# A change to a kernel

A Trainium2 kernel in raw Bass. Each change is traced through the code before it is run; then its result is given, and at the end why.

## The inputs

From the reference program:

~~~python
kernel_name = 'mk_prb_d1_jaxref_r8_1775c2'
~~~

The reference program's inputs, by name, type and shape:

~~~text
L0_attn_hidden_states: float32 [8, 256, 128]
L0_attn_Wq: float32 [128, 128]
L0_attn_Wf: float32 [128, 128]
L0_attn_Wi: float32 [128, 128]
L0_attn_g_weight: float32 [128]
L0_attn_Wo: float32 [128, 128]
L0_ffn_centroids: float32 [8, 128]
L0_ffn_Wp: float32 [128, 128]
L0_ffn_bp: float32 [128]
L0_ffn_W1: float32 [8, 128, 512]
L0_ffn_b1: float32 [8, 512]
L0_ffn_W2: float32 [8, 512, 128]
L0_ffn_b2: float32 [8, 128]
~~~

## The kernel

This version passes the check below. Parts that the changes do not touch are left out, as marked.

~~~python
from contextlib import ExitStack
import numpy as np
import concourse.bass as bass
from concourse import mybir
F32 = mybir.dt.float32
F32R = mybir.dt.float32r
BF16 = mybir.dt.bfloat16
I32 = mybir.dt.int32
U32 = mybir.dt.uint32
ALU = mybir.AluOpType
ACT = mybir.ActivationFunctionType
AX = mybir.AxisListType
P = 128
# ... lines 14 to 29 left out
):
    BATCH, T, D = x_in.shape
    H = 8
    DK = D // H
    E, _, F = w1_in.shape
    N = BATCH * T
    NB = N // P
    GB = 2
    G = BATCH // GB
    GT = GB * T
    BPG = GT // P
    TOPK = 2
    PAIRS = TOPK * NB
    TILES = (N * TOPK + E * (P - 1)) // P
    FC = F // P
    BANK = 512
    TP = T + 2
    QUAD = 4
    QUADS = DK // QUAD
    STEPS = G * DK
    LN_EPS = RMS_EPS = 1e-5
    MAX_NORM, BALL_EPS, NORM_CAP = 0.95, 1e-7, 0.99
    ARG_MIN = float(np.float32(1.0) + np.float32(BALL_EPS))
# ... lines 53 to 59 stand in the diff
    assert D == P and GB == 2 and GT == BANK and F == BANK and TILES == 39 and DK * H == D and N & (N - 1) == 0
    STATES = 6
    PRODUCTS = 2 * QUAD
    W1S = 4
    TURNS = 2
    XRS = 6
    XTS = 3
# ... lines 67 to 79 stand in the diff
        def sb(name, shape, dt=F32):
# ... lines 81 to 92 stand in the diff
        xn_t = sb("xn_t", [P, BATCH, T + 3])
        stats = sb("stats", [P, NB, 6])
        mean_var = sb("mean_var", [P, NB, 2])
        var = sb("var", [P, NB])
        rstd = sb("rstd", [P, NB])
# ... lines 98 to 100 left out
        wf = sb("wf", [P, D])
        wi = sb("wi", [P, D])
# ... lines 103 to 109 stand in the diff
        gw = sb("gw", [P, 1])
        w1 = [sb(f"w1_{i}", [P, F]) for i in range(W1S)]
# ... lines 112 to 132 stand in the diff
        tile_row = sb("tile_row", [1, TILES])
        not_first = sb("not_first", [P, E, NB])
        first_slot = sb("first_slot", [P, TILES, PAIRS], BF16)
        pair_no = sb("pair_no", [P, PAIRS], BF16)
        token_no = sb("token_no", [P, 1])
        q_t = sb("q_t", [P, G, GT])
# ... lines 139 to 149 stand in the diff
        o_sq = sb("o_sq", [P, GT])
        att = sb("att", [P, GT])
        rms = sb("rms", [P, 3, BPG])
        cent = sb("cent", [E, D])
        cent_sq = sb("cent_sq", [E, D])
        cent_p = sb("cent_p", [E, D])
# ... lines 156 to 162 stand in the diff
        xnorm = sb("xnorm", [P, NB])
        r_tok = [sb(f"r_tok{i}", [P, NB]) for i in range(8)]
# ... lines 165 to 170 stand in the diff
        u_c = sb("u_c", [P, TOPK, NB])
        weight = sb("weight", [P, TOPK, NB])
# ... lines 173 to 177 left out
        of_slot = sb("of_slot", [P, TOPK, NB, E])
# ... lines 179 to 198 left out
        lane_no = halves_of_y[:, 0:P * PAIRS].rearrange("p (a k) -> p a k", k=PAIRS)
# ... lines 200 to 204 left out
        s_w = sem("s_w")
        s_b1in = sem("s_b1in")
        s_b2in = sem("s_b2in")
        s_wo = sem("s_wo")
        s_w2 = sem("s_w2")
        s_const = sem("s_const")
        s_spread = sem("s_spread")
        s_neg = sem("s_neg")
        s_dve = sem("s_dve")
        s_xr = sem("s_xr")
        s_xt = sem("s_xt")
        s_wpp = sem("s_wpp")
        s_wpc = sem("s_wpc")
# ... lines 218 to 221 left out
        s_cn = sem("s_cn")
        s_cvp = sem("s_cvp")
# ... lines 224 to 230 stand in the diff
        s_xtp = sem("s_xtp")
        s_xnt = sem("s_xnt")
        s_proj = sem("s_proj")
        s_taken = sem("s_taken")
        s_dvp = sem("s_dvp")
# ... lines 236 to 245 stand in the diff
        s_route = sem("s_route")
        s_rank = sem("s_rank")
# ... lines 248 to 254 left out
        s_weight = sem("s_weight")
        s_diag = sem("s_diag")
        s_vb = sem("s_vb")
        s_scan = sem("s_scan")
# ... lines 259 to 287 left out
        def in_quads(a):
            return a.rearrange("p (c q h) -> p c q h", c=QUAD, h=H)
        def by_quad(a):
            return a.rearrange("p (h q c) -> p c q h", h=H, c=QUAD)
        def tiles_of(g):
            return slice(g * BPG, (g + 1) * BPG)
        def batches_of(g):
            return slice(g * GB, (g + 1) * GB)
# ... lines 296 to 305 stand in the diff
            return xn_t[:, batches_of(g), 2:T + 2]
        def taken(kind, g):
            return 1 + [k for k, (a, b, _) in enumerate(PROJ) if (a, b) == (kind, g)][0]
# ... lines 309 to 330 left out
        made = {}
        block = ctx.enter_context(nc.Block())
        @block.gpsimd
        def _(pool):
            V = nc.gpsimd
            count = [0]
            def link(ins, name=None):
                count[0] += 1
                ins.then_inc(s_const, 1)
                pool.wait_ge(s_const, count[0])
                if name:
                    made[name] = count[0]
            link(V.memset(ones[:], 1.0), "ones")
            link(V.memset(ident[:], 0.0))
# ... lines 345 to 354 stand in the diff
            link(V.iota(iota_e8[:], [[1, E]], base=E, channel_multiplier=0, allow_small_or_imprecise_dtypes=True))
# ... lines 356 to 370 stand in the diff
            link(V.affine_select(out=head_of[:], in_=head_of[:], compare_op=ALU.is_ge,
                                 fill=0.0, base=DK - 1, pattern=[[DK, H]], channel_multiplier=-1))
            link(V.tensor_copy(head_ones[:].rearrange("p (r h) -> p r h", h=H),
                               head_of[:].unsqueeze(1).to_broadcast([P, DK, H])), "head_ones")
# ... lines 375 to 386 stand in the diff
                V.indirect_dma_start(
                    out=xs[t % XRS][:], out_offset=None, in_=xn_dram,
                    in_offset=bass.IndirectOffsetOnAxis(ap=source[:, t:t + 1], axis=0)).then_inc(s_xs[t % XRS], 16)
# ... lines 390 to 430 left out
        def _(sp):
            for g in range(G):
                sp.dma_start(x_sb[:, tiles_of(g), :], x_rows[:, tiles_of(g), :]).then_inc(s_x[g], 16)
            sp.dma_start(wi[:], wi_in).then_inc(s_w, 16)
            sp.dma_start(wf[:], wf_in).then_inc(s_w, 16)
            sp.dma_start(wq[:], wq_in).then_inc(s_w, 16)
# ... lines 437 to 450 stand in the diff
            owner = None
            for t in range(TILES):
                if t % EACH_LOAD == 0:
                    owner = expert_registers(sp, "w1_of", t, min(t + EACH_LOAD, TILES))
                if t >= W1S:
                    sp.wait_ge(s_l1, t - W1S + 1)
                load_w1(t, owner[t % EACH_LOAD])
            for u in range(YBS):
                sp.wait_ge(s_ys[u], 16 * len(range(u, TILES, YBS)))
            ys_rows = ys_dram.rearrange("(k n p) d -> p k n d", k=TOPK, p=P)
            for g in (0, 2, 1, 3):
                for k in range(TOPK):
                    sp.dma_start(y_rows[:, k, tiles_of(g), :], ys_rows[:, k, tiles_of(g), :]).then_inc(s_yg[g], 16)
            for g in range(len(BY_PE), G):
                sp.wait_ge(s_last, g - len(BY_PE) + 1)
                sp.dma_start(out_rows[:, tiles_of(g), :], acc[:, tiles_of(g), :]).then_inc(s_out, 16)
            sp.wait_ge(s_out, 16 * (G - len(BY_PE)))
            sp.wait_ge(s_out_a, 16 * len(BY_PE))
        @block.scalar
        def _(act):
            A = nc.scalar
            act.dma_start(wp[:], wp_in).then_inc(s_wp, 16)
            act.dma_start(cent[:], cent_in).then_inc(s_cent, 16)
            act.dma_start(bp, bp_in.rearrange("(p o) -> p o", o=1)).then_inc(s_wp, 16)
# ... lines 475 to 514 stand in the diff
                last.then_inc(s_xn, 1)
            def channel_major(g):
                act.wait_ge(s_xtp, g + 1)
                A.copy(channels(g), bank[g % 2][:].rearrange("p (b t) -> p b t", b=GB)).then_inc(s_xnt, 1)
            def take(kind, g):
                k = taken(kind, g) - 1
                b = PROJ[k][2]
                act.wait_ge(s_proj, k + 1)
                rows = bank[b][:].rearrange("p (b t) -> p b t", b=GB)
                if kind == "i":
                    A.copy(v_t[:, g, :], bank[b][:]).then_inc(s_taken, 1)
                elif kind == "f":
                    A.activation(gate[:, batches_of(g), 1:T + 1], rows, ACT.Sigmoid).then_inc(s_taken, 1)
                elif kind == "q":
# ... lines 529 to 541 stand in the diff
                low_part(g)
                take("i", g)
# ... lines 544 to 546 left out
            act.wait_ge(s_const, made["edges"])
# ... lines 548 to 554 left out
            channel_major(3)
# ... lines 556 to 563 stand in the diff
            low_part(3)
# ... lines 565 to 574 stand in the diff
                    act.wait_ge(s_l1, t - XTS + 1)
                A.copy(xs_t[t % XTS][:], turned_rows[t % TURNS]).then_inc(s_xst, 1)
            def gelu(t, e):
# ... lines 578 to 580 left out
                for c in range(FC):
                    last = A.activation(hg[t % HGS][:, c * P:(c + 1) * P], bank[6 + t % 2][:, c * P:(c + 1) * P], ACT.Gelu,
                                        bias=b1[:, bass.ds(e, 1), c:c + 1].rearrange("p o c -> p (o c)"))
                last.then_inc(s_hg, 1)
# ... lines 585 to 626 left out
            for g in BY_PE:
                act.wait_ge(s_ysum, g + 1)
                A.copy(acc[:, tiles_of(g), :].rearrange("p n d -> p (n d)"), bank[6 + g][:]).then_inc(s_fin, 1)
# ... lines 630 to 632 left out
        def _(pe):
            M = nc.tensor
            pe.wait_ge(s_const, made["ones"])
            for _ in range(WARM):
                M.matmul(bank[6][:, 0:P], ones[:], ones[:], start=True, stop=True)
# ... lines 638 to 691 stand in the diff
                    last = M.transpose(bank[g % 2][:, j * P:(j + 1) * P], xn[:, g * BPG + j, :], ident[:])
                last.then_inc(s_xtp, 1)
            weights_of = {"i": wi_q, "f": wf, "q": wq}
            def project(kind, g):
                k = taken(kind, g) - 1
                b = PROJ[k][2]
                pe.wait_ge(s_taken, last_in_bank(k))
                if kind == "s":
                    pe.wait_ge(s_taken, taken("q", g))
                    M.matmul(bank[b][:], head_ones[:], q_t[:, g, :], start=True, stop=True).then_inc(s_proj, 1)
                else:
                    M.matmul(bank[b][:], weights_of[kind][:], following(g) if kind == "i" else channels(g), start=True, stop=True).then_inc(s_proj, 1)
            def of_step(i, b):
                return bank[2 * i + b][:, BANK - TP:BANK] if b == 0 else bank[2 * i + b][:, 0:TP]
            def values_differences(g):
                pe.wait_ge(s_xnt, g + 1)
                if g >= 1:
                    pe.wait_ge(s_dvl, g)
                for b in range(GB):
                    rows = xn_t[:, g * GB + b, :]
                    M.matmul(of_step(1, b), wi_q[:], rows[:, 0:TP], start=True, stop=False)
                    last = M.matmul(of_step(1, b), wi_neg[:], rows[:, 1:TP + 1], start=False, stop=True)
                last.then_inc(s_dvp, 1)
# ... lines 715 to 721 stand in the diff
                project("f", g)
                less_high_part(g)
# ... lines 724 to 731 stand in the diff
            turn_group(2)
# ... lines 733 to 738 left out
            pe.wait_ge(s_const, made["routing"])
            taken_by = chosen[:].rearrange("p n e -> p (n e)")
            M.matmul(bank[7][:, 0:NB * E], before[:], taken_by, start=True, stop=True)
            M.matmul(bank[7][:, NB * E:2 * NB * E], ones[:], taken_by, start=True, stop=True).then_inc(s_rank, 1)
            pe.wait_ge(s_b1in, 16)
            pe.wait_ge(s_const, made["gwo"])
            pe.wait_ge(s_taken, taken("i", 2))
            M.transpose(bank[6][:, 0:E * FC], b1_rows[:], ident[0:E * FC, 0:E * FC])
            M.matmul(bank[6][:, P:P + D], turn_q[:], gwo[:], start=True, stop=True).then_inc(s_b1g, 1)
            less_high_part(3)
            project("i", 3)
            for g in range(G):
# ... lines 751 to 766 stand in the diff
                if q == 0 and g > 0:
                    pe.wait_ge(s_att_sb, g)
                for c in range(QUAD):
                    n = k * QUAD + c
                    pe.wait_ge(*multiplied(n))
                    last = M.matmul(bank[4][32 * c:32 * (c + 1), :], gather[:, q, :], qstate[:, n % PRODUCTS, :],
                                    start=(q == 0), stop=(q == QUADS - 1), tile_position=(0, 32 * c))
                last.then_inc(s_red, 1)
            def output(g):
                pe.wait_ge(s_ot, g + 1)
                for j in range(BPG):
                    last = M.matmul(bank[4][:, j * D:(j + 1) * D], o_t[:, j * P:(j + 1) * P], gwo_q[:], start=True, stop=True)
                last.then_inc(s_att, 1)
            def norms(g, ps):
                pe.wait_ge(s_osq, g + 1)
                for j in range(BPG):
# ... lines 783 to 789 stand in the diff
            pe.wait_ge(s_told_d, 1)
            for h in range(TOPK):
                pe.wait_ge(s_lane, h + 1)
# ... lines 793 to 801 stand in the diff
                    pe.wait_ge(s_yb, max(t - 3, 0))
                pe.wait_ge(s_xs[t % XRS], 16 * (t // XRS + 1))
                M.transpose(turned_rows[t % TURNS], xs[t % XRS][:], ident[:]).then_inc(s_tr, 1)
            def first_layer(t, c):
# ... lines 806 to 810 left out
                ins = M.matmul(bank[6 + t % 2][:, c * P:(c + 1) * P], w1[t % W1S][:, c * P:(c + 1) * P],
                               xs_t[t % XTS][:], start=True, stop=True)
                if c == FC - 1:
                    ins.then_inc(s_l1, 1)
            def second_layer(t, e, c):
                if c == 0:
# ... lines 817 to 826 stand in the diff
            def unit(u):
                s, part = u // PER_TILE, u % PER_TILE
                if part < FC:
# ... lines 830 to 838 left out
            pe.wait_ge(s_const, made["gather"])
            for n in range(STEPS):
                if n + 2 < STEPS:
                    spread_v(n + 2)
                if n == FIRST_STEP:
                    pe.wait_ge(s_taken, len(PROJ))
# ... lines 845 to 851 stand in the diff
                half = (begin + end) // 2
# ... lines 853 to 865 left out
            for g in BY_PE:
                pe.wait_ge(s_acc, g + 1)
                pe.wait_ge(s_yg[g], 16 * TOPK)
                for j in range(BPG):
                    n = g * BPG + j
                    M.matmul(bank[6 + g][:, j * D:(j + 1) * D], ident[:], acc[:, n, :], start=True, stop=False)
                    for k in range(TOPK):
                        last = M.matmul(bank[6 + g][:, j * D:(j + 1) * D], weigh[:, k, n, :], y_rows[:, k, n, :],
# ... lines 874 to 876 left out
        def _(dve):
            V = nc.vector
            chain = [0]
            def settled(ins):
                chain[0] += 1
                ins.then_inc(s_dve, 1)
                return chain[0]
            def link(ins):
                dve.wait_ge(s_dve, settled(ins))
# ... lines 886 to 892 left out
            def centroids():
# ... lines 894 to 896 left out
                dve.wait_ge(s_dve, n)
                n = settled(V.tensor_reduce(cent_s[:, 0:1], cent_sq[:], AX.X, ALU.add))
                yield
                dve.wait_ge(s_dve, n)
                for ins in rsqrt(cent_s[:, 2:3], cent_s[:, 0:1], cent_s[:, 1:2]):
                    n = settled(ins)
                    yield
                    dve.wait_ge(s_dve, n)
                n = settled(V.tensor_scalar(cent_s[:, 3:4], cent_s[:, 2:3], MAX_NORM, 1.0, ALU.mult, ALU.min))
                yield
                dve.wait_ge(s_dve, n)
# ... lines 908 to 916 stand in the diff
                dve.wait_ge(s_dve, n)
                n = settled(V.tensor_scalar(c_n2[:], c_sum[:, 0:E], NORM_CAP, None, ALU.min))
                yield
                dve.wait_ge(s_dve, n)
                V.tensor_scalar(c_om[:], c_n2[:], -1.0, 1.0, ALU.mult, ALU.add).then_inc(s_cn, 1)
# ... lines 922 to 927 left out
            def aggregate(first, last):
                for n in range(first * BPG, last * BPG):
                    ins = V.bn_aggr(mean_var[:, n, :], stats[:, n, :])
# ... lines 931 to 939 left out
            dve.wait_ge(s_dve, n)
# ... lines 941 to 945 left out
            dve.wait_ge(s_dve, n)
            n = settled(V.tensor_scalar(var[:], mean_var[:, :, 1], LN_EPS, None, ALU.add))
            dve.wait_ge(s_dve, n)
# ... lines 949 to 955 stand in the diff
            for _ in sums:
                pass
            def tok(a):
# ... lines 959 to 974 stand in the diff
            link(V.tensor_scalar(xnorm[:], r_tok[5][:], c_sum[:, E:E + 1], 0.0, ALU.add, ALU.max))
            for ins in rsqrt(r_tok[1][:], xnorm[:], r_tok[2][:]):
                link(ins)
# ... lines 978 to 1002 left out
            def weights():
# ... lines 1004 to 1018 left out
                dve.wait_ge(s_dve, n)
                n = settled(V.reciprocal(u_a[:, 1, :], u_b[:, 1, :]))
                yield
                dve.wait_ge(s_dve, n)
                n = settled(V.tensor_tensor(r_tok[0][:], u_b[:, 0, :], u_a[:, 1, :], ALU.mult))
                yield
                dve.wait_ge(s_dve, n)
                n = settled(V.tensor_scalar(r_tok[1][:], r_tok[0][:], 1.0, None, ALU.add))
                yield
                dve.wait_ge(s_dve, n)
                n = settled(V.reciprocal(weight[:, 0, :], r_tok[1][:]))
# ... lines 1030 to 1035 stand in the diff
                next(of_tokens)
            rank = bank[7][:, 0:NB * E].rearrange("p (n e) -> p e n", e=E)
# ... lines 1038 to 1068 left out
            V.tensor_scalar(own[:, 0:TILES], own_s[:], float(E - 1), None, ALU.min).then_inc(s_own, 1)
# ... lines 1070 to 1074 left out
            def scan(n):
                g = n // DK
# ... lines 1077 to 1088 stand in the diff
                dve.wait_ge(s_scan, n + 1)
                dve.wait_ge(s_taken, taken("q", g))
                if n >= PRODUCTS:
                    dve.wait_ge(s_red, n // QUAD - 1)
                V.tensor_tensor(qstate[:, n % PRODUCTS, :].rearrange("p (b t) -> p b t", b=GB), state[n % STATES][:, :, 1:T + 1],
                                q_t[:, g, :].rearrange("p (b t) -> p b t", b=GB), ALU.mult).then_inc(s_qs, 1)
            def add_up(g):
                dve.wait_ge(s_red, (g + 1) * QUADS)
# ... lines 1097 to 1101 left out
            def finish(g):
# ... lines 1103 to 1115 left out
                for j in range(BPG):
                    n = g * BPG + j
                    ins = V.scalar_tensor_tensor(out=acc[:, n, :], in0=(att if g < G - 1 else bank[4])[:, j * D:(j + 1) * D],
# ... lines 1119 to 1148 left out
            for g in range(len(BY_PE), G):
                dve.wait_ge(s_yg[g], 16 * TOPK)
                for k in range(TOPK):
                    for n in range(g * BPG, (g + 1) * BPG):
                        ins = V.scalar_tensor_tensor(out=acc[:, n, :], in0=y_rows[:, k, n, :], scalar=weight[:, k, n:n + 1],
# ... lines 1154 to 1175 left out
~~~

## The check

Each version is built for the chip and then run in the instruction-level simulator with its race detector on. The run must end, and the outputs must be finite and agree with the reference within bounds. A version can fail by a data race, a semaphore race, a deadlock, NaN or inf, wrong values, a read of memory that it has not written, or a refusal by the build. The simulator fills memory that was never written with NaN and refuses most reads of bytes that still belong to an earlier tile. The race detector takes semaphore waits and drains, with what follows from them, as order. Queue order serves between TensorE's matmuls and transposes, except in the row-tile case below; on another engine it does not order a compute instruction's write after an earlier compute instruction's read, whatever the distance. It also counts as data races, when nothing orders them, two engines on one PSUM bank and 32-partition quadrant, reads included; two matmuls from different row tiles of one tiling mode into one bank and quadrant; and two Pool instructions in which different Q7 cores both read or both write the same 16 partitions, the cores being counted from each operand's start partition. A wait on an engine's compute instruction covers its earlier compute instructions. Most reads of SBUF or PSUM bytes last written under another tensor's name are refused, padding included.

## Change 1, to the kernel above

~~~diff
--- before.py
+++ after.py
@@ -53,7 +53,7 @@
     FAR = 1e30
     RSQRT_GUESS = float(0x5F3759DF)
     NEWTON = 3
-    WARM = 20
+    WARM = 8
     QSCALE = float(DK) ** -0.5
     ROWS_OUT = TOPK * N
     SH = P.bit_length() - 1
@@ -67,13 +67,14 @@
     HGS = 3
     YBS = 4
     PER_TILE = 2 * FC + 1
-    PER_STEP = 6
+    PER_STEP = 7
     FIRST_STEP = 2
     UNITS = (TILES + 1) * PER_TILE
-    ON_POOL = tuple(n for n in range(5, STEPS) if n % 5 == 0)
+    ON_POOL = tuple(n for n in range(6, STEPS) if n % 7 in (0, 3, 5))
     VALUES_AT = (4, 8, 12, 19)
     DIAGONALS_FROM = 20
-    b2_dram = nc.dram_tensor("second_biases", (2, E, D), F32R).ap()
+    BIASES_FROM = 21
+    HALF = P // 2
     xn_dram = nc.dram_tensor("normalised_rows", (N, D), F32).ap()
     ys_dram = nc.dram_tensor("expert_rows_out", (ROWS_OUT, D), F32).ap()
     with ExitStack() as ctx:
@@ -81,12 +82,15 @@
             return ctx.enter_context(nc.sbuf_tensor(name, shape, dt))
         def sem(name):
             return ctx.enter_context(nc.semaphore(name))
-        pair = [ctx.enter_context(nc.psum_tensor(f"pair{i}", [P, GB, BANK], F32)) for i in range(2)]
-        bank = [pair[i // 2][:, i % 2, :] for i in range(4)]
-        bank += [ctx.enter_context(nc.psum_tensor(f"bank{i}", [P, BANK], F32)) for i in range(4, 8)]
+        banks = ctx.enter_context(nc.psum_tensor("banks", [P, 8, BANK], F32))
+        bank = [banks[:, i, :] for i in range(8)]
+        pair = [banks[:, 2 * i:2 * i + 2, :] for i in range(2)]
         expert_out = bank[5][:, 0:P]
         turned_rows = [bank[5][:, P:2 * P], bank[5][:, 2 * P:3 * P]]
         norm2_ps = pair[0][:, 0, 0:BPG]
+        beside = [[pair[i][:, 0, BANK - TP - P:BANK - TP], pair[i][:, 1, TP:TP + P]] for i in range(2)]
+        both_beside = [bass.AP(tensor=banks[:].tensor, offset=2 * i * BANK + BANK - TP - P,
+                               ap=[[8 * BANK, P], [2 * TP + P, 2], [1, P]]) for i in range(2)]
         x_sb = sb("x_sb", [P, NB, D])
         acc = x_sb
         xn = sb("xn", [P, NB, D])
@@ -103,7 +107,8 @@
         wi_q = sb("wi_q", [P, D])
         wi_neg = sb("wi_neg", [P, D])
         wp = sb("wp", [P, D])
-        wpc = sb("wpc", [P, 2, D])
+        wz = sb("wz", [P, D + E + 1])
+        wpc_t = sb("wpc_t", [P, D])
         wo = sb("wo", [P, D])
         gwo = sb("gwo", [P, D])
         gwo_q = wo
@@ -112,21 +117,21 @@
         w2 = sb("w2", [P, E, FC * D])
         b1_rows = sb("b1_rows", [E * FC, P])
         b1 = sb("b1", [P, E, FC])
-        b2_rows = sb("b2_rows", [32 + E, D])
-        b2_high = sb("b2_high", [32 + E, D], F32R)
-        b2_low = sb("b2_low", [32 + E, D], F32R)
-        b2_parts = sb("b2_parts", [2, E * D], F32R)
+        b2_rows = sb("b2_rows", [E, D])
+        rows_e = sb("rows_e", [E, P])
+        b2_of = sb("b2_of", [P, BPG, D])
         warm = sb("warm", [P, 1])
         ident = sb("ident", [P, P])
         centre = sb("centre", [P, P])
         turn_q = sb("turn_q", [P, P])
         minus = sb("minus", [P, P], F32R)
         ones = sb("ones", [P, P])
-        ones_r = sb("ones_r", [2, P], F32R)
         before = sb("before", [P, P])
         head_of = sb("head_of", [P, H])
         head_ones = sb("head_ones", [P, D])
-        spread = sb("spread", [P, DK, D], F32R)
+        ident2 = sb("ident2", [P, HALF])
+        spread = sb("spread", [P, DK // 2, D], F32R)
+        block_of = sb("block_of", [P, NB])
         gather = sb("gather", [P, QUADS, QUAD * H])
         iota_e = sb("iota_e", [P, E])
         iota_e8 = sb("iota_e8", [P, E])
@@ -139,11 +144,10 @@
         x_t = q_t
         gate = sb("gate", [P, BATCH, TP])
         v_t = sb("v_t", [P, G, GT])
-        dv_hi = sb("dv_hi", [P, BATCH, TP], F32R)
-        dv_lo = sb("dv_lo", [P, BATCH, TP], F32R)
+        dv = [sb(f"dv{i}", [P, BATCH, TP], F32R) for i in range(2)]
         state = [sb(f"state{i}", [P, GB, TP]) for i in range(STATES)]
         qstate = sb("qstate", [P, PRODUCTS, GT])
-        xp_sq = qstate
+        dv_moved = state[0][:].rearrange("p b t -> p (b t)")
         q_sum = sb("q_sum", [P, G, GT])
         q_v = q_sum
         o_t = sb("o_t", [P, GT])
@@ -156,7 +160,10 @@
         cent_s = sb("cent_s", [E, 4])
         cp_bp = sb("cp_bp", [P, E + 1])
         cp_prod = sb("cp_prod", [P, 2 * E + 1])
-        to_cp = sb("to_cp", [P, E + 1])
+        z_stats = sb("z_stats", [P, 2 * 3, 6])
+        z_mean_var = sb("z_mean_var", [P, 2 * 3, 2])
+        z_sq = sb("z_sq", [P, 2 * 3])
+        zz = sb("zz", [P, NB])
         c_sum = sb("c_sum", [P, 2 * E + 1])
         c_n2 = sb("c_n2", [P, E])
         c_om = sb("c_om", [P, E])
@@ -165,6 +172,8 @@
         r_big = [sb(f"r_big{i}", [P, NB, E]) for i in range(7)]
         hot = sb("hot", [P, TOPK, NB, E])
         chosen = sb("chosen", [P, NB, E])
+        comb = sb("comb", [P, NB, E])
+        comb_t = sb("comb_t", [NB * E, P])
         m12 = sb("m12", [P, TOPK, NB])
         u_a = sb("u_a", [P, TOPK, NB])
         u_b = sb("u_b", [P, TOPK, NB])
@@ -224,7 +233,7 @@
         s_cv = sem("s_cv")
         s_zp = sem("s_zp")
         s_zq = sem("s_zq")
-        s_rp = sem("s_rp")
+        s_zread = sem("s_zread")
         s_rstd = sem("s_rstd")
         s_xn = sem("s_xn")
         s_xd = sem("s_xd")
@@ -236,10 +245,14 @@
         s_dvr = sem("s_dvr")
         s_dvh = sem("s_dvh")
         s_dvl = sem("s_dvl")
-        s_b2h = sem("s_b2h")
-        s_b2l = sem("s_b2l")
-        s_b2out = sem("s_b2out")
-        s_b2 = sem("s_b2")
+        s_rowse = sem("s_rowse")
+        s_b2all = sem("s_b2all")
+        s_b2of = sem("s_b2of")
+        s_comb = sem("s_comb")
+        s_combt = sem("s_combt")
+        s_swap1 = sem("s_swap1")
+        s_swap2 = sem("s_swap2")
+        s_swap3 = sem("s_swap3")
         s_b1g = sem("s_b1g")
         s_b1 = sem("s_b1")
         s_gwo = sem("s_gwo")
@@ -296,10 +309,15 @@
         PROJ = [("f", 0, 4), ("i", 0, 5), ("f", 1, 6), ("i", 1, 4), ("f", 2, 5), ("i", 2, 6), ("f", 3, 4), ("i", 3, 5)]
         PROJ += [("q", g, (4, 5, 6, 4)[g]) for g in range(G)]
         PROJ += [("s", g, (5, 6, 4, 6)[g]) for g in range(G)]
-        Z_BANK = (4, 0, 1, 4)
         RC = E + 1
         bp = cp_bp[:, E:E + 1]
-        ROUTE_COLS = NB * RC
+        Z_BANK, PER_BANK, Z_BANKS, Z_BY_DVE = 2, 3, 6, 2
+        def z_of(n):
+            return banks[:, Z_BANK + n // PER_BANK, n % PER_BANK * (D + RC):(n % PER_BANK + 1) * (D + RC)]
+        def z_in_bank(i):
+            return banks[:, Z_BANK + i, 0:PER_BANK * (D + RC)].rearrange("p (n c) -> p n c", c=D + RC)
+        def route_columns(first, last):
+            return banks[:, Z_BANK:Z_BANK + Z_BANKS - 1, 0:PER_BANK * (D + RC)].rearrange("p b (n c) -> p b n c", c=D + RC)[:, :, :, first:last]
         def channels(g):
             return xn_t[:, batches_of(g), 1:T + 1]
         def following(g):
@@ -345,10 +363,16 @@
             link(V.affine_select(out=ident[:], in_=ident[:], compare_op=ALU.not_equal, fill=1.0,
                                  base=0, pattern=[[-1, P]], channel_multiplier=1), "ident")
             link(V.tensor_scalar(centre[:], ident[:], 1.0 / D, None, ALU.subtract), "centre")
+            link(V.tensor_tensor(ident2[:], ident[:, 0:HALF], ident[:, HALF:P], ALU.add), "ident2")
+            link(V.iota(first_slot[:], [[P, TILES], [0, PAIRS]], base=0, channel_multiplier=0, allow_small_or_imprecise_dtypes=True))
+            link(V.iota(lane_no, [[1, P], [0, PAIRS]], base=0, channel_multiplier=0, allow_small_or_imprecise_dtypes=True))
             link(V.memset(xn_t[:, :, 0:1], 0.0))
             link(V.memset(xn_t[:, :, T + 1:T + 3], 0.0))
             link(V.memset(gate[:, :, 0:1], 0.0))
             link(V.memset(gate[:, :, T + 1:TP], 0.0), "edges")
+            pool.wait_ge(s_w, 48)
+            link(V.tensor_copy(in_quads(wi_q[:]), by_quad(wi[:])))
+            link(V.tensor_scalar(wi_neg[:], wi_q[:], -1.0, None, ALU.mult), "weights")
             link(V.affine_select(out=before[:], in_=ones[:], compare_op=ALU.is_gt, fill=0.0,
                                  base=0, pattern=[[1, P]], channel_multiplier=-1), "before")
             link(V.iota(iota_e[:], [[1, E]], base=0, channel_multiplier=0, allow_small_or_imprecise_dtypes=True))
@@ -356,15 +380,11 @@
             link(V.iota(tile_row[:], [[P, TILES]], base=0, channel_multiplier=0, allow_small_or_imprecise_dtypes=True))
             link(V.memset(not_first[:], 1.0))
             link(V.memset(not_first[:, :, 0], 0.0), "routing")
+            link(V.iota(token_no[:], [[0, 1]], base=P, channel_multiplier=-1, allow_small_or_imprecise_dtypes=True))
+            link(V.iota(pair_no[:], [[-1, PAIRS]], base=PAIRS - 1, channel_multiplier=0, allow_small_or_imprecise_dtypes=True), "slots")
             link(V.tensor_copy(in_quads(turn_q[:]), by_quad(ident[:])))
-            pool.wait_ge(s_w, 48)
-            link(V.tensor_copy(in_quads(wi_q[:]), by_quad(wi[:])))
-            link(V.tensor_scalar(wi_neg[:], wi_q[:], -1.0, None, ALU.mult), "weights")
             pool.wait_ge(s_wo, 32)
             link(V.tensor_scalar(gwo[:], wo[:], gw[:, 0:1], None, ALU.mult), "gwo")
-            pool.wait_ge(s_b2l, 1)
-            V.dma_start(b2_dram[0, :, :], b2_high[0:E, :]).then_inc(s_b2out, 16)
-            V.dma_start(b2_dram[1, :, :], b2_low[32:32 + E, :]).then_inc(s_b2out, 16)
             link(V.memset(head_of[:], QSCALE))
             link(V.affine_select(out=head_of[:], in_=head_of[:], compare_op=ALU.is_ge,
                                  fill=0.0, base=0, pattern=[[-DK, H]], channel_multiplier=1))
@@ -375,12 +395,13 @@
             link(V.memset(gather[:], 0.0))
             for q in range(QUADS):
                 link(V.tensor_copy(gather[:, q, q * H:(q + 1) * H], head_of[:]), "gather")
-            link(V.iota(token_no[:], [[0, 1]], base=P, channel_multiplier=-1, allow_small_or_imprecise_dtypes=True))
-            link(V.iota(pair_no[:], [[-1, PAIRS]], base=PAIRS - 1, channel_multiplier=0, allow_small_or_imprecise_dtypes=True))
-            link(V.iota(first_slot[:], [[P, TILES], [0, PAIRS]], base=0, channel_multiplier=0, allow_small_or_imprecise_dtypes=True))
-            link(V.iota(lane_no, [[1, P], [0, PAIRS]], base=0, channel_multiplier=0, allow_small_or_imprecise_dtypes=True), "slots")
-            pool.wait_ge(s_b2out, 32)
-            V.dma_start(b2_parts[:], b2_dram.rearrange("k e d -> k (e d)")).then_inc(s_b2, 16)
+            link(V.memset(block_of[:], 1.0))
+            link(V.affine_select(out=block_of[:], in_=block_of[:], compare_op=ALU.is_ge,
+                                 fill=0.0, base=0, pattern=[[-E, NB]], channel_multiplier=1))
+            link(V.affine_select(out=block_of[:], in_=block_of[:], compare_op=ALU.is_ge,
+                                 fill=0.0, base=E - 1, pattern=[[E, NB]], channel_multiplier=-1))
+            link(V.tensor_tensor(block_of[:, 0:8], block_of[:, 0:8], block_of[:, 8:16], ALU.add))
+            link(V.tensor_tensor(block_of[:, 0:4], block_of[:, 0:4], block_of[:, 4:8], ALU.add), "blocks")
             def fetch_rows(t):
                 if t >= XRS:
                     pool.wait_ge(s_tr, t - XRS + 1)
@@ -437,14 +458,26 @@
             sp.dma_start(wo[:], wo_in).then_inc(s_wo, 16)
             sp.dma_start(gw[:], gw_in.rearrange("(p o) -> p o", o=1)).then_inc(s_wo, 16)
             sp.dma_start(b1_rows[:], b1_in.rearrange("e (c p) -> (e c) p", p=P)).then_inc(s_b1in, 16)
-            for k in range(2):
-                sp.dma_start(b2_rows[32 * k:32 * k + E, :], b2_in).then_inc(s_b2in, 16)
+            sp.dma_start(b2_rows[:], b2_in).then_inc(s_b2in, 16)
             sp.wait_ge(s_x[G - 1], 16)
             sp.dma_start(w2[:].rearrange("p e (c d) -> p e c d", c=FC),
                          w2_in.rearrange("e (c p) d -> p e c d", p=P)).then_inc(s_w2, 16)
             for g in range(G):
                 sp.wait_ge(s_xn, g + 1)
                 sp.dma_start(xn_rows[:, tiles_of(g), :], xn[:, tiles_of(g), :]).then_inc(s_xd, 16)
+            def values_of(i, rows, g):
+                return dv[i][rows, batches_of(g), :].rearrange("p b t -> p (b t)").bitcast(F32)
+            lower, upper = slice(0, HALF), slice(HALF, P)
+            for g in range(G):
+                sp.wait_ge(s_dvr, g + 1)
+                if g > 0:
+                    sp.wait_ge(s_swap3, 16 * g)
+                sp.dma_start(dv_moved[lower, :], values_of(0, upper, g)).then_inc(s_swap1, 16)
+                sp.wait_ge(s_swap1, 16 * (g + 1))
+                sp.wait_ge(s_dvl, g + 1)
+                sp.dma_start(values_of(0, upper, g), values_of(1, lower, g)).then_inc(s_swap2, 16)
+                sp.wait_ge(s_swap2, 16 * (g + 1))
+                sp.dma_start(values_of(1, lower, g), dv_moved[lower, :]).then_inc(s_swap3, 16)
             def load_w1(t, e):
                 sp.dma_start(w1[t % W1S][:], w1_in[bass.ds(e, 1), :, :].rearrange("o d f -> (o d) f")).then_inc(s_w1[t % W1S], 16)
             sp.wait_ge(s_own, 1)
@@ -475,40 +508,41 @@
             act.wait_ge(s_const, made["ones"])
             A.activation(warm[:], ones[:, 0:1], ACT.Sigmoid)
             act.wait_ge(s_const, made["ident"])
+            act.wait_ge(s_const, made["ident2"])
             def spread_quad(q):
-                A.copy(spread[:, q * QUAD:(q + 1) * QUAD, :].rearrange("p c (h k) -> p c h k", h=H),
-                       ident[:].rearrange("p (c q h) -> p c q h", c=QUAD, h=H)[:, :, q, :].unsqueeze(3).to_broadcast([P, QUAD, H, DK])
+                A.copy(spread[:, 2 * q:2 * q + 2, :].rearrange("p c (h k) -> p c h k", h=H),
+                       ident2[:].rearrange("p (c q h) -> p c q h", c=QUAD // 2, h=H)[:, :, q, :].unsqueeze(3).to_broadcast([P, QUAD // 2, H, DK])
                        ).then_inc(s_spread, 1)
             def channel_raw(g):
                 act.wait_ge(s_xr, g + 1)
-                A.copy(x_t[:, g, :], bank[g][:]).then_inc(s_xt, 1)
-            def squares_of_projection(g):
-                act.wait_ge(s_zp, g + 1)
-                A.activation(xp_sq[:, g, :], bank[Z_BANK[g]][:], ACT.Square).then_inc(s_zq, 1)
+                A.copy(x_t[:, g, :], bank[g % 2][:]).then_inc(s_xt, 1)
+            def squares_of_projection(n):
+                act.wait_ge(s_zp, n // PER_BANK + 1)
+                A.activation(qstate[:, n // BPG, n % BPG * D:(n % BPG + 1) * D], z_of(n)[:, 0:D], ACT.Square, accum_out=zz[:, n:n + 1]).then_inc(s_zq, 1)
             spread_quad(0)
+            spread_quad(1)
             channel_raw(0)
             act.wait_ge(s_wpp, 1)
-            A.copy(wpc[:].rearrange("p a b -> p (a b)"), bank[5][:, 0:2 * D]).then_inc(s_wpc, 1)
+            A.copy(wz[:, 0:D], bank[7][:, 0:D])
+            A.copy(wpc_t[:], bank[7][:, D:2 * D]).then_inc(s_wpc, 1)
             channel_raw(1)
-            squares_of_projection(0)
             act.wait_ge(s_cpe, 1)
             A.copy(cp_bp[:, 0:E], bank[6][:, 0:E]).then_inc(s_cpt, 1)
             A.activation(cp_prod[:, 0:E], bank[6][:, 0:E], ACT.Square)
             act.wait_ge(s_wp, 32)
             A.activation(cp_prod[:, E:E + 1], bp, ACT.Square)
             A.activation(cp_prod[:, E + 1:2 * E + 1], bank[6][:, 0:E], ACT.Copy, scale=bp).then_inc(s_cpt, 1)
-            squares_of_projection(1)
             act.wait_ge(s_cvp, 1)
-            A.copy(to_cp[:], bank[5][:, 2 * D:2 * D + RC]).then_inc(s_cv, 1)
+            A.copy(wz[:, D:D + RC], bank[7][:, 2 * D:2 * D + RC]).then_inc(s_cv, 1)
             channel_raw(2)
             channel_raw(3)
-            squares_of_projection(2)
-            squares_of_projection(3)
-            act.wait_ge(s_b2in, 32)
-            for k in range(2):
-                A.copy(b2_high[32 * k:32 * k + E, :], b2_rows[32 * k:32 * k + E, :]).then_inc(s_b2h, 1)
+            for n in range(Z_BY_DVE * PER_BANK, NB):
+                squares_of_projection(n)
             A.activation(minus[:], ident[:], ACT.Copy, scale=-1.0).then_inc(s_neg, 1)
-            A.copy(ones_r[:], ones[0:2, :]).then_inc(s_neg, 1)
+            spread_quad(2)
+            spread_quad(3)
+            A.copy(rows_e[:].rearrange("p (n e) -> p n e", e=E),
+                   ident[0:E, 0:E].unsqueeze(1).to_broadcast([E, NB, E])).then_inc(s_rowse, 1)
             def normalise(g):
                 for n in range(g * BPG, (g + 1) * BPG):
                     last = A.activation(xn[:, n, :], x_sb[:, n, :], ACT.Identity, bias=shift[:, n:n + 1], scale=rstd[:, n:n + 1])
@@ -529,13 +563,13 @@
                     A.activation(q_t[:, g, :], bank[b][:], ACT.Silu).then_inc(s_taken, 1)
                 else:
                     A.copy(q_sum[:, g, :], bank[b][:]).then_inc(s_taken, 1)
-            differences = pair[1][:].rearrange("p b t -> p (b t)")[:, BANK - TP:BANK + TP].rearrange("p (b t) -> p b t", b=GB)
+            differences = pair[1].rearrange("p b t -> p (b t)")[:, BANK - TP:BANK + TP].rearrange("p (b t) -> p b t", b=GB)
             def high_part(g):
                 act.wait_ge(s_dvp, g + 1)
-                A.copy(dv_hi[:, batches_of(g), :], differences).then_inc(s_dvh, 1)
+                A.copy(dv[0][:, batches_of(g), :], differences).then_inc(s_dvh, 1)
             def low_part(g):
                 act.wait_ge(s_dvr, g + 1)
-                A.copy(dv_lo[:, batches_of(g), :], differences).then_inc(s_dvl, 1)
+                A.copy(dv[1][:, batches_of(g), :], differences).then_inc(s_dvl, 1)
             def take_first_four(g):
                 high_part(g)
                 take("f", g)
@@ -556,8 +590,6 @@
             take_first_four(2)
             high_part(3)
             take("f", 3)
-            for q in range(1, QUADS):
-                spread_quad(q)
             act.wait_ge(s_b1g, 1)
             A.copy(b1[:].rearrange("p e c -> p (e c)"), bank[6][:, 0:E * FC]).then_inc(s_b1, 1)
             A.copy(gwo_q[:], bank[6][:, P:P + D]).then_inc(s_gwo, 1)
@@ -565,10 +597,16 @@
             take("i", 3)
             for g in range(G):
                 take("q", g)
+            for g in range(2):
+                take("s", g)
             act.wait_ge(s_tile, 1)
             A.activation(told[:, 0:TILES, :], in_tile[:], ACT.Copy, scale=token_no[:, 0:1]).then_inc(s_told_a, 1)
-            for g in range(G):
+            for g in range(2, G):
                 take("s", g)
+            act.wait_ge(s_const, made["blocks"])
+            act.wait_ge(s_b2all, 1)
+            for i in range(BPG):
+                A.activation(b2_of[:, i, :], bank[5][:, 0:D], ACT.Copy, scale=block_of[:, i:i + 1]).then_inc(s_b2of, 1)
             def turned(t):
                 act.wait_ge(s_tr, max(t + 1, TURNS))
                 if t >= XTS:
@@ -638,54 +676,40 @@
             pe.wait_ge(s_const, made["ident"])
             def turn_raw(g):
                 pe.wait_ge(s_x[g], 16)
+                if g >= 2:
+                    pe.wait_ge(s_xt, g - 1)
                 for j in range(BPG):
-                    last = M.transpose(bank[g][:, j * P:(j + 1) * P], x_sb[:, g * BPG + j, :], ident[:])
+                    last = M.transpose(bank[g % 2][:, j * P:(j + 1) * P], x_sb[:, g * BPG + j, :], ident[:])
                 last.then_inc(s_xr, 1)
-            def routing_product(g):
-                pe.wait_ge(s_xt, g + 1)
-                if g == 3:
-                    pe.wait_ge(s_zq, 1)
-                M.matmul(bank[Z_BANK[g]][:], wpc[:, 0, :], x_t[:, g, :], start=True, stop=True).then_inc(s_zp, 1)
-            def with_centroids(g):
-                for j in range(BPG):
-                    c = (g * BPG + j) * RC
-                    M.matmul(bank[7][:, c:c + RC], x_t[:, g, j * P:(j + 1) * P], to_cp[:], start=True, stop=True)
-            def projected_norms(g):
-                pe.wait_ge(s_zq, g + 1)
-                for j in range(BPG):
-                    c = ROUTE_COLS + g * BPG + j
-                    last = M.matmul(bank[7][:, c:c + 1], xp_sq[:, g, j * P:(j + 1) * P], ones[:, 0:1], start=True, stop=True)
-                return last
+            def routing_product(n):
+                pe.wait_ge(s_xt, n // BPG + 1)
+                ins = M.matmul(z_of(n), x_t[:, n // BPG, n % BPG * P:(n % BPG + 1) * P], wz[:], start=True, stop=True)
+                if n % PER_BANK == PER_BANK - 1 or n == NB - 1:
+                    ins.then_inc(s_zp, 1)
             turn_raw(0)
             pe.wait_ge(s_const, made["centre"])
             pe.wait_ge(s_wp, 32)
-            M.matmul(bank[5][:, 0:D], centre[:], wp[:], start=True, stop=True)
-            M.matmul(bank[5][:, D:2 * D], wp[:], centre[:], start=True, stop=True).then_inc(s_wpp, 1)
+            M.matmul(bank[7][:, 0:D], centre[:], wp[:], start=True, stop=True)
+            M.matmul(bank[7][:, D:2 * D], wp[:], centre[:], start=True, stop=True).then_inc(s_wpp, 1)
             turn_raw(1)
-            pe.wait_ge(s_wpc, 1)
-            routing_product(0)
             pe.wait_ge(s_cp, 1)
             M.transpose(bank[6][:, 0:E], cent_p[:], ident[0:E, 0:E]).then_inc(s_cpe, 1)
-            routing_product(1)
+            pe.wait_ge(s_wpc, 1)
             pe.wait_ge(s_cpt, 1)
-            M.matmul(bank[5][:, 2 * D:2 * D + RC], wpc[:, 1, :], cp_bp[:], start=True, stop=True).then_inc(s_cvp, 1)
+            M.matmul(bank[7][:, 2 * D:2 * D + RC], wpc_t[:], cp_bp[:], start=True, stop=True).then_inc(s_cvp, 1)
             pe.wait_ge(s_cpt, 2)
             M.matmul(bank[6][:, 0:2 * E + 1], ones[:], cp_prod[:], start=True, stop=True).then_inc(s_csum, 1)
             turn_raw(2)
+            pe.wait_ge(s_cv, 1)
+            for n in range(0, 2 * BPG):
+                routing_product(n)
             turn_raw(3)
-            pe.wait_ge(s_cv, 1)
-            with_centroids(0)
-            with_centroids(1)
-            projected_norms(0)
-            projected_norms(1)
-            routing_product(2)
-            with_centroids(2)
-            routing_product(3)
-            with_centroids(3)
-            projected_norms(2)
-            projected_norms(3).then_inc(s_rp, 1)
+            pe.wait_ge(s_cn, 1)
+            for n in range(2 * BPG, NB):
+                routing_product(n)
             def turn_group(g):
                 pe.wait_ge(s_xn, g + 1)
+                pe.wait_ge(s_xt, G)
                 if g >= 2:
                     pe.wait_ge(s_xnt, g - 1)
                 for j in range(BPG):
@@ -715,7 +739,7 @@
             def less_high_part(g):
                 pe.wait_ge(s_dvh, g + 1)
                 for b in range(GB):
-                    last = M.matmul(of_step(1, b), minus[:], dv_hi[:, g * GB + b, :], start=False, stop=True, skip_group_check=True)
+                    last = M.matmul(of_step(1, b), minus[:], dv[0][:, g * GB + b, :], start=False, stop=True, skip_group_check=True)
                 last.then_inc(s_dvr, 1)
             def first_four(g):
                 values_differences(g)
@@ -724,8 +748,9 @@
                 project("i", g)
             pe.wait_ge(s_w, 48)
             pe.wait_ge(s_const, made["weights"])
-            pe.wait_ge(s_neg, 2)
-            pe.wait_ge(s_cn, 1)
+            pe.wait_ge(s_neg, 1)
+            pe.wait_ge(s_zq, NB - Z_BY_DVE * PER_BANK)
+            pe.wait_ge(s_zread, 1)
             turn_group(0)
             turn_group(1)
             first_four(0)
@@ -751,16 +776,30 @@
                 if g == 2:
                     pe.wait_ge(s_gwo, 1)
                 project("q", g)
+            pe.wait_ge(s_const, made["head_ones"])
+            for g in range(2):
+                project("s", g)
             def spread_v(n):
                 g, j = n // DK, n % DK
                 if n >= 2:
                     pe.wait_ge(s_scan, n - 1)
-                pe.wait_ge(s_dvl, g + 1)
+                pe.wait_ge(s_swap3, 16 * (g + 1))
                 if n % DK == NORMS_AT + 2 and g > 0:
                     norms(g - 1, norm2_ps)
+                if n == BIASES_FROM:
+                    pe.wait_ge(s_comb, 1)
+                    M.transpose(beside[n % 2][0], comb[:].rearrange("p n e -> p (n e)"), ident[:])
+                if 0 < n - BIASES_FROM <= NB // 2:
+                    if n == BIASES_FROM + 1:
+                        pe.wait_ge(s_combt, 1)
+                        pe.wait_ge(s_b2of, BPG)
+                    for k in range(2):
+                        m = 2 * (n - BIASES_FROM - 1) + k
+                        rows = slice(m // BPG * BPG * E, (m // BPG + 1) * BPG * E)
+                        M.matmul(beside[n % 2][k], comb_t[rows, :], b2_of[rows, m % BPG, :], start=True, stop=True)
                 for b in range(GB):
-                    M.matmul(of_step(n % 2, b), spread[:, j, :], dv_hi[:, g * GB + b, :], start=True, stop=False)
-                    last = M.matmul(of_step(n % 2, b), spread[:, j, :], dv_lo[:, g * GB + b, :], start=False, stop=True)
+                    last = M.matmul(of_step(n % 2, b), spread[:, j // QUAD * 2 + j % 2, :], dv[j % QUAD // 2][:, g * GB + b, :],
+                                    start=True, stop=True)
                 last.then_inc(s_vb, 1)
             def gather_quad(k):
                 g, q = k // QUADS, k % QUADS
@@ -783,7 +822,6 @@
                     last = M.matmul(ps[:, j:j + 1], o_sq[:, j * P:(j + 1) * P], ones[:, 0:1], start=True, stop=True)
                 last.then_inc(s_norm, 1)
             pe.wait_ge(s_spread, QUADS)
-            pe.wait_ge(s_dvl, G)
             spread_v(0)
             spread_v(1)
             pe.wait_ge(s_told_a, 1)
@@ -793,9 +831,12 @@
                 for k in range(h * NB, (h + 1) * NB):
                     last = M.matmul(bank[7][:, 0:2 * TILES], in_lane[:, :, k], told[:, :, k], start=(k == 0), stop=(k == PAIRS - 1))
             last.then_inc(s_inv, 1)
-            pe.wait_ge(s_const, made["head_ones"])
-            for g in range(G):
+            for g in range(2, G):
                 project("s", g)
+            pe.wait_ge(s_rowse, 1)
+            pe.wait_ge(s_b2in, 16)
+            pe.wait_ge(s_taken, taken("s", 0))
+            M.matmul(bank[5][:, 0:D], rows_e[:], b2_rows[:], start=True, stop=True).then_inc(s_b2all, 1)
             def expert_turn(t):
                 if t >= TURNS:
                     pe.wait_ge(s_xst, t)
@@ -817,10 +858,9 @@
                     pe.wait_ge(s_hg, t + 1)
                     pe.wait_ge(s_yb, t)
                     pe.wait_ge(s_xst, min(t + 3, TILES))
-                    M.matmul(expert_out, ones_r[:], b2_parts[:, bass.ds(e * D, D)], start=True, stop=False)
                 ins = M.matmul(expert_out, hg[t % HGS][:, c * P:(c + 1) * P],
                                w2[:, bass.ds(e, 1), c * D:(c + 1) * D].rearrange("p o f -> p (o f)"),
-                               start=False, stop=(c == FC - 1))
+                               start=(c == 0), stop=(c == FC - 1))
                 if c == FC - 1:
                     ins.then_inc(s_l2, 1)
             owner = [None]
@@ -845,7 +885,7 @@
                     pe.wait_ge(s_own, 1)
                     pe.wait_ge(s_b1, 1)
                     pe.wait_ge(s_w2, 16)
-                    pe.wait_ge(s_b2, 16)
+                    pe.wait_ge(s_b2of, BPG)
                     expert_turn(0)
                     expert_turn(1)
                 begin, end = units_by(n - 1), units_by(n)
@@ -908,9 +948,6 @@
                 V.tensor_scalar(cent_p[:], cent[:], cent_s[:, 3:4], None, ALU.mult).then_inc(s_cp, 1)
                 yield
             def centroid_sums():
-                dve.wait_ge(s_b2h, 2)
-                V.tensor_tensor(b2_low[32:32 + E, :], b2_rows[32:32 + E, :], b2_high[32:32 + E, :], ALU.subtract).then_inc(s_b2l, 1)
-                yield
                 dve.wait_ge(s_csum, 1)
                 n = settled(V.tensor_copy(c_sum[:], bank[6][:, 0:2 * E + 1]))
                 yield
@@ -949,7 +986,7 @@
             sums = centroid_sums()
             for k, ins in enumerate(rsqrt(rstd[:], var[:], halves[:])):
                 n = settled(ins)
-                if k >= 6:
+                if k >= 3:
                     next(sums, None)
                 dve.wait_ge(s_dve, n)
             V.scalar_tensor_tensor(out=shift[:], in0=mean_var[:, :, 0], scalar=-1.0, in1=rstd[:], op0=ALU.mult, op1=ALU.mult).then_inc(s_rstd, 1)
@@ -959,16 +996,33 @@
                 return a[:].unsqueeze(2).to_broadcast([P, NB, E])
             def exp(a):
                 return a.unsqueeze(1).to_broadcast([P, NB, E])
-            products = bank[7][:, 0:ROUTE_COLS].rearrange("p (n e) -> p n e", e=RC)
-            squared = bank[7][:, ROUTE_COLS:ROUTE_COLS + NB]
+            own_z = range(Z_BY_DVE * PER_BANK)
+            for n in own_z:
+                dve.wait_ge(s_zp, n // PER_BANK + 1)
+                last = V.bn_stats(z_stats[:, n, :], z_of(n)[:, 0:D])
+            link(last)
+            for n in own_z:
+                last = V.bn_aggr(z_mean_var[:, n, :], z_stats[:, n, :])
+            link(last)
+            link(V.tensor_tensor(z_sq[:], z_mean_var[:, :, 0], z_mean_var[:, :, 0], ALU.mult))
+            link(V.tensor_tensor(z_sq[:], z_sq[:], z_mean_var[:, :, 1], ALU.add))
+            n = settled(V.tensor_scalar(zz[:, 0:len(own_z)], z_sq[:], float(D), None, ALU.mult))
             dve.wait_ge(s_cn, 1)
             dve.wait_ge(s_const, made["routing"])
-            dve.wait_ge(s_rp, 1)
-            n = settled(V.tensor_tensor(r_tok[3][:], squared, rstd[:], ALU.mult))
-            V.tensor_tensor(r_big[0][:], products[:, :, 0:E], tok(rstd), ALU.mult)
+            dve.wait_ge(s_zq, NB - Z_BY_DVE * PER_BANK)
             dve.wait_ge(s_dve, n)
-            n = settled(V.scalar_tensor_tensor(out=r_tok[4][:], in0=products[:, :, E], scalar=2.0, in1=r_tok[3][:], op0=ALU.mult, op1=ALU.add))
+            n = settled(V.tensor_tensor(r_tok[3][:], zz[:], rstd[:], ALU.mult))
+            last = z_of(NB - 1)[:, D:]
+            V.tensor_tensor(r_big[0][:, 0:NB - 1, :].rearrange("p (b n) e -> p b n e", n=PER_BANK), route_columns(D, D + E),
+                            tok(rstd)[:, 0:NB - 1, :].rearrange("p (b n) e -> p b n e", n=PER_BANK), ALU.mult)
+            V.tensor_scalar(r_big[0][:, NB - 1, :], last[:, 0:E], rstd[:, NB - 1:NB], None, ALU.mult)
             dve.wait_ge(s_dve, n)
+            V.scalar_tensor_tensor(out=r_tok[4][:, 0:NB - 1].rearrange("p (b n o) -> p b n o", n=PER_BANK, o=1),
+                                   in0=route_columns(D + E, D + RC), scalar=2.0,
+                                   in1=r_tok[3][:, 0:NB - 1].rearrange("p (b n o) -> p b n o", n=PER_BANK, o=1), op0=ALU.mult, op1=ALU.add)
+            V.scalar_tensor_tensor(out=r_tok[4][:, NB - 1:NB], in0=last[:, E:RC], scalar=2.0, in1=r_tok[3][:, NB - 1:NB],
+                                   op0=ALU.mult, op1=ALU.add).then_inc(s_zread, 1)
+            dve.wait_ge(s_zread, 1)
             n = settled(V.tensor_tensor(r_tok[5][:], r_tok[4][:], rstd[:], ALU.mult))
             V.tensor_tensor(r_big[6][:], r_big[0][:], exp(c_sum[:, E + 1:2 * E + 1]), ALU.add)
             dve.wait_ge(s_dve, n)
@@ -1030,6 +1084,12 @@
                 yield
                 dve.wait_ge(s_dve, n)
                 V.tensor_tensor(weight[:, 1, :], r_tok[0][:], weight[:, 0, :], ALU.mult).then_inc(s_weight, 1)
+                yield
+                dve.wait_ge(s_weight, 1)
+                n = settled(V.tensor_tensor(of_slot[:], hot[:], weight[:].unsqueeze(3).to_broadcast([P, TOPK, NB, E]), ALU.mult))
+                yield
+                dve.wait_ge(s_dve, n)
+                V.tensor_tensor(comb[:], of_slot[:, 0, :, :], of_slot[:, 1, :, :], ALU.add).then_inc(s_comb, 1)
                 yield
             of_tokens = weights()
             for _ in range(4):
@@ -1077,12 +1137,17 @@
                 dve.wait_ge(s_vb, n + 1)
                 if g > 0 and n % DK == NORMS_AT + 2:
                     next(finishing)
+                if n == BIASES_FROM:
+                    V.tensor_copy(comb_t[:], beside[n % 2][0]).then_inc(s_combt, 1)
+                if 0 < n - BIASES_FROM <= NB // 2:
+                    tiles = slice(2 * (n - BIASES_FROM - 1), 2 * (n - BIASES_FROM))
+                    V.tensor_tensor(x_sb[:, tiles, :], both_beside[n % 2], x_sb[:, tiles, :], ALU.add)
                 dve.wait_ge(s_taken, taken("f", g))
                 if n >= STATES:
                     dve.wait_ge(*multiplied(n - STATES))
                 V.tensor_tensor_scan(state[n % STATES][:].rearrange("p b t -> p (b t)"),
                                      gate[:, batches_of(g), :].rearrange("p b t -> p (b t)"),
-                                     pair[n % 2][:].rearrange("p b t -> p (b t)")[:, BANK - TP:BANK + TP], 0.0,
+                                     pair[n % 2].rearrange("p b t -> p (b t)")[:, BANK - TP:BANK + TP], 0.0,
                                      ALU.mult, ALU.add).then_inc(s_scan, 1)
             def times_q(n):
                 g = n // DK
~~~

### Trace

1. Hunks, in order.
- Constants: WARM 8, PER_STEP 7, a new ON_POOL, BIASES_FROM 21, HALF 64; `b2_dram` goes.
- PSUM becomes one `banks` tensor with views `bank`, `pair`, `beside`, `both_beside`.
- SBUF: `wz`, `wpc_t`, `rows_e`, `b2_of`, `ident2`, `block_of`, `z_*`, `zz`, `comb`, `comb_t`; `spread` halves; `dv[0]`, `dv[1]` replace `dv_hi`, `dv_lo`; `dv_moved` is a view of `state[0]`.
- Semaphores: `s_zread`, `s_rowse`, `s_b2all`, `s_b2of`, `s_comb`, `s_combt`, `s_swap1..3` come; `s_rp` and the `s_b2*` set go.
- Pool: constants reordered; `block_of` built.
- SP: three swap DMAs per group through `dv_moved`.
- ACT: squares per token tile, `b2_of`, `rows_e`, half-size spread.
- PE: routing product per tile, `spread_v` with one matmul per batch and with biases beside it, moved `project("s")`, no bias matmul.
- DVE: `z` statistics, `comb`, bias adds during scans.

2. Numbers. With D=128, H=8: DK=16, QUADS=4. GT=512 and GB=2 give T=256, TP=258. TILES=39 and the power-of-two N give N=2048, E=8, NB=16, G=4, BPG=4, STEPS=64.

3. Does the stacked spread compute the same values? After the swaps `dv[0]` holds high 0..63 over low 0..63, and `dv[1]` holds high 64..127 over low 64..127. Channel is c*32+q*8+h. Step j takes `dv[j % QUAD // 2]`, that is channels 64*(c//2) up, and `spread[:, j // QUAD * 2 + j % 2, :]`, whose rows p have a one where p%64 = (c%2)*32+q*8+h. Step 0 uses spread 0 and dv 0; step 6 (q=1, c=2) uses spread 2 and dv 1; step 15 uses spread 7 and dv 1. High and low add in one contraction of 128. The values agree.

4. Are the swaps ordered against writers and readers of `dv`? `sp.wait_ge(s_dvr, g + 1)` follows the PE read of `dv[0]`, hence ACT's high part. swap2 overwrites `dv[0]` upper after `s_swap1` and after `s_dvl`. swap3 overwrites `dv[1]` lower after `s_swap2`. The next group's swap1 waits `s_swap3 >= 16*g`. Inside SP, each step waits on the full 16 per transfer, as the Trainium skill's DMA page requires. PE waits `s_swap3 >= 16*(g+1)` before it reads group g. This part closes.

5. What about `dv_moved` against the scans? `dv_moved = state[0][:]...`, and the DMAs touch partitions 0 to 63, all 516 columns, for g = 0, 1, 2, 3. `scan(0)` writes `state[n % STATES]` = `state[0]`, all partitions.
What precedes scan(0): `dve.wait_ge(s_vb, 1)`, then `s_taken` for f of group 0. `s_vb` reaches 1 from `spread_v(0)`, which waits `s_swap3 >= 16*(0+1)` = 16. So only group 0's swaps are known done. Groups 1, 2 and 3 still have swap1 writing and swap3 reading `state[0]`.

6. Could something else order groups 1 to 3 before scan(0)? The removed `pe.wait_ge(s_dvl, G)` would not cover a DMA anyway. PE has passed `less_high_part(3)` (s_dvr = 4), and ACT's takes come after `low_part(3)` (s_dvl = 4). Those facts permit the swaps; they do not show them finished. The `s_swap*` names are new, so every wait on them is printed: SP's own, and the one in `spread_v`. SP's wait for `s_swap3` stops at 48, as the g=3 trip; nothing waits for 64 until `spread_v(48)`.
The indirect route is SP's later work: `s_own` wait, then w1 loads. Their completion reaches PE through first-layer units, which start in the step loop at `FIRST_STEP` = 2, after `spread_v(0)`. DVE's chain before the scans runs through routing, PE's inversion and Pool's constants. Nothing in that chain waits on a swap of groups 1 to 3.
The reverse order does not exist either: SP's swap trips wait on `s_dvr`, `s_dvl` and swaps only, never on `s_scan`. Thus scan(0)'s write and swap3 of g=3, which reads `state[0]` lower, are unordered; so are the swaps of g=1 and g=2. Then `times_q(0)` reads `state[0]` with the same exposure to swap1's writes. The DMAs probably finish long before scan(0) in time, but elapsed time is not order.

7. Routing PSUM: z_of takes 137 columns, 3 per bank = 411 of 512, banks 2 to 7. Bank 7's wpc and cv columns are read before `s_cv`; PE waits for it. Bank 6's sums are read before `s_cn`, waited on before n = 8. ACT squares tiles 6..15; DVE waits `s_zq >= 10` before its column reads. PE reuse waits `s_zq` 10 and `s_zread` 1. Banks 0 and 1 wait `s_xt`. Nothing is open here.

8. Bias parts: beside columns are 126..253 of the even bank and 258..385 of the odd; the stride 2*258+128 = 644 takes 126 to 770 = 512+258. `block_of` column i is one where n%4 = i, and rows m//4*32 pick four tiles, so `b2_of[rows, m % BPG]` gives tile m. Row tiles of 32 reach one bank again only two steps later, after `s_scan`. `s_b2of` and `s_combt` are waited on at n = 22. Bank 5 is written after take s 0, and expert turns wait `s_b2of` 4. That closes.

9. Could the build object to `dv` filled through `bitcast(F32)` and then read as float32r? The Trainium skill does not say; the bitcast keeps source and destination dtype equal, so no cast arises on a hardware queue.

10. Weighing: the build and numerics appear sound. The fault is the staging buffer `state[0]`, shared by SP's swaps for groups 1 to 3 and by scan(0) with no wait between them. It does not depend on schedule for a detector that counts order and not elapsed time. The forecast is a data race in SBUF.

Verdict before the run: it fails with a data race (chance of passing: 7 in 100).

### Result

The version failed with a data race.

~~~text
RaceCondition: Single-core race (core 0)
WRITE(state0) without proper synchronization with prior op READ(state0) that updates s_swap3 to 48, but this WRITE only waited on s_swap3 >= 16. The prior op is SDMA packets on HWDGE queue of SP (qSPDynamicHW) engines 0,1,2,3,4,5,6,7,8,9,10,11,12,13,14,15 (#24 on engine 0).
Prior Instruction I-630 :  SP DMACopy wait:S[s_swap2]>=48 out=[dt.float32@dv1_set+1032:[[2064, 64], [1, 516]]] in=[dt.float32@state0_set:[[516, 64], [1, 516]]] queue=qSPDynamicHW mode=Copy oob_is_err=True cce_op=AluOpType.bypass single_packet=False ant_dge_precooked=False  update:S[s_swap3]+=16
Current Instruction I-5370 : DVE TensorScalarPtr wait:S[s_taken]>=1 out=[dt.float32@state0_set:[[516, 128], [1, 516]]] in=[dt.float32@gate_set:[[2064, 128], [1, 516]], 0, dt.float32@banks_set+254:[[4096, 128], [1, 516]]] op0=AluOpType.mult reverse0=False op1=AluOpType.add reverse1=False apply_transpose=False is_tensor_scalar_addr=False is_scalar_tensor_tensor=True is_tensor_tensor_scan=True negate_second_output=False  update:S[s_scan]++1
~~~

## Trying a fix

Steps 5 and 6 found it: I-630, raising `s_swap3` to 48, is group 2's third swap reading `state0`; I-5370 is `scan(0)`, whose chain reaches only 16. All groups' swaps must precede `spread_v(0)`; its one wait also orders group 3, without another buffer.

~~~diff
--- before.py
+++ after.py
@@ -784,5 +784,5 @@
                 if n >= 2:
                     pe.wait_ge(s_scan, n - 1)
-                pe.wait_ge(s_swap3, 16 * (g + 1))
+                pe.wait_ge(s_swap3, 16 * G)
                 if n % DK == NORMS_AT + 2 and g > 0:
                     norms(g - 1, norm2_ps)
~~~

With 64 counted before `spread_v(0)`, its `s_vb` increment carries the end of all twelve swaps to `scan(0)`. The count is reached: four trips of 16, each needing only `s_dvr` and `s_dvl`, whose producers PE queues before the spreads. No space is added. What remains is a later fault that the early stop hid: `comb` and its left-out callers, the bias adds on `x_sb`, or the Pool products. These keep the chance below certainty. Chance of passing: 77 in 100.

The patched version passed the check.

The passing run confirms that ordering all swaps before `spread_v(0)` removes the race; the patched version was not run on a chip. It cures the fault and gives up overlap of later groups' swaps with the first scans. The try's "must precede `spread_v(0)`" is stricter than the need: the swaps have to end before `scan(0)` writes `state[0]`, and a wait for 64 on the Vector engine there would order them too. The forecast's "whose producers PE queues" is wrong for `s_dvl`: ACT's `low_part` raises it. Its "What remains is a later fault" is not borne out: its doubts about left-out callers, the bias adds and the Pool products were guesses, and the run met no such fault.

## Why change 1 failed

The deciding rule comes from the code and from the Trainium skill's DMA page: only the full completion count shows that a DMA has landed, so a write by compute to a buffer must be ordered after the completion of every transfer that uses it, here by the full count, unless that transfer is itself ordered after compute's use. In the printed lines of the kernel before change 1 no DMA stages through a state buffer. A chip is exposed too: a late swap would move scan output into `dv[1]`, or overwrite `state[0]` before `times_q(0)` reads it.

The trace in hindsight. Steps 5 and 6 decided it and hold.

Step 2 is false where it lets "TILES=39 and the power-of-two N" alone give N=2048 and E=8: N=1024 with E=24 also gives (2048 + 3048)//128 = 39. The values are still right: the message's gate row of 2064 is 8*258, so BATCH is 8 and N = 8*256 = 2048, whence E=8.

Step 1 is false in a detail where it says that the `s_b2*` set goes: `s_b2in` stays, and PE waits on it. Step 6's "probably finish long before scan(0) in time" is a guess.

On step 9: the Trainium skill's DMA page counts a float32r destination as a cast, which is for GpSimd's queue only. The `bitcast(F32)` makes both sides float32, so the step's conclusion stands.

The patched version leaves the lines of steps 3, 7 and 8 unchanged, so its pass bears out their conclusions in the simulator; in step 4 it raises PE's count.

To carry over. When DMAs for several groups stage through a buffer that compute will later write, check every group's transfers against that write: each must be ordered before the write, as by a wait for its full completion count, or after compute's last use of the buffer, as by a wait before its issue. The count for the group that compute consumes covers only the transfers up to that group.
